# A change to a kernel

A Trainium2 kernel in raw Bass. Each change is traced through the code before it is run; then its result is given, and at the end why.

## The inputs

From the reference program:

~~~python
kernel_name = 'mk_gnn_resnorm_d2_gnn_r8_2a0757'
~~~

The reference program's inputs, by name, type and shape:

~~~text
x: float32 [12500, 128]
src: int32 [200000]
dst: int32 [200000]
edge_attr_128: float32 [200000, 128]
L0_gnn_W_l: float32 [128, 128]
L0_gnn_W_r: float32 [128, 128]
L0_gnn_att: float32 [4, 32]
L0_gnn_bias: float32 [128]
L0_gnn_ln_gamma: float32 [128]
L0_gnn_ln_beta: float32 [128]
L1_gnn_W1: float32 [128, 128]
L1_gnn_b1: float32 [128]
L1_gnn_W2: float32 [128, 128]
L1_gnn_b2: float32 [128]
~~~

## The kernel

This version passes the check below. Parts that the changes do not touch are left out, as marked.

~~~python
from contextlib import ExitStack
import concourse.bass as bass
from concourse import mybir
F32 = mybir.dt.float32
I32 = mybir.dt.int32
ALU = mybir.AluOpType
ACT = mybir.ActivationFunctionType
AX = mybir.AxisListType
P = 128
D = 128
H = 4
C = D // H
T = 8
G = P * T
U = 4
# ... lines 16 to 20 left out
DW = D + H
PITCH = 144
BIG = 2.0 ** 112
GAT_SLOPE, MLP_SLOPE, EPS = 0.2, 0.01, 1e-5
SOFT_LINKS = 5
EXTRA = 0
LAST = 2
# ... lines 28 to 40 stand in the diff
        at = a * (self.c // ring) + b
        return at if self.j is None else self.j * (a * (self.u // ring)) + at
    def at_least(self, n):
        return self.j is not None or self.c >= n
def node_loop(eng, pairs, stages):
    def steps(j, numbers):
        for c in numbers:
            for stage, lag in stages:
                if j is not None or 0 <= c - lag < pairs:
                    stage(Group(j, c - lag, UP))
    steps(None, range(UP))
# ... lines 52 to 74 stand in the diff
            n = max(hi - lo, 0) * width
            while len(pool) < used + n:
                pool.append(eng.alloc_register(f"{tag}_{len(pool)}"))
            regs, used = pool[used:used + n], used + n
            if n:
                eng.load(regs, table[0:1, bass.ds(lo * width if j is None else j * (U * width) + lo * width, n)])
            held.append((lo, width, regs))
        def near(k, g):
# ... lines 83 to 92 stand in the diff
    with eng.While(lambda: eng.snap(n) <= eng.snap(span[1])):
        body()
        eng.reg_add(n, n, 1)
def wait_alone(eng, waits, sem, value):
    eng.wait_ge(sem, value)
    eng.sem_inc(waits, 1)
class Chain:
    def __init__(self, eng, sem):
        self.eng, self.sem, self.base, self.n = eng, sem, 0, 0
    def at(self, base, n=0):
        self.base, self.n = base, n
# ... lines 104 to 106 left out
    def link(self, ins):
        self.mark(ins)
        self.eng.wait_ge(self.sem, self.base + self.n)
def build(nc, a, out, edges, groups, blocks):
    nodes, real = blocks * P, REAL
    pairs = blocks // 2
    assert groups % U == 0 and groups > U and pairs % UP == 0 and pairs > UP
    assert nodes - 2 * UP * P <= real <= nodes - SPAN
    assert edges % T == 0 and 0 < groups * G - edges < G
    ctx = ExitStack()
    with ctx:
        def sb(name, shape, dt=F32):
            return ctx.enter_context(nc.sbuf_tensor(name, shape, dt))
        def pb(name, shape):
            return ctx.enter_context(nc.psum_tensor(name, shape, F32))
        xl_table = nc.dram_tensor("xl_table", (nodes, DW), F32, kind="Internal").ap()
        xr_table = nc.dram_tensor("xr_table", (nodes + P, D), F32, kind="Internal").ap()
# ... lines 124 to 129 stand in the diff
        node_row = sb("node_row", [P, P])
        ids_i = sb("ids_i", [P, blocks], I32)
        node_id = sb("node_id", [P, blocks])
        w_lr = sb("w_lr", [P, 2 * D + H])
        w1, w2 = sb("w1", [P, D]), sb("w2", [P, D])
        att = sb("att", [P, D])
# ... lines 136 to 144 left out
        ends_i = sb("ends_i", [1, 2 * groups], I32)
# ... lines 146 to 148 left out
        spans = sb("spans", [1, 2 * groups], I32)
        starts = sb("starts", [1, groups + EXTRA + 2], I32)
        spots = groups // U + LAST
        homes = sb("homes", [1, spots + 2], I32)
# ... lines 153 to 155 left out
        src_idx = [sb(f"src_idx{s}", [P, T], I32) for s in range(U)]
        dst_near = [sb(f"dst_near{s}", [P, T + 2], I32) for s in range(U)]
        dst_row = [sb(f"dst_row{s}", [P, G + T], I32) for s in range(U)]
        xr_win = [sb(f"xr_win{s}", [P, D]) for s in range(U)]
        xr_more = sb("xr_more", [P, D])
        node_of = [sb(f"node_of{s}", [P, G]) for s in range(2)]
# ... lines 162 to 187 left out
        back = pT1[:, 3 * P:3 * P + 2 * H]
# ... lines 189 to 194 left out
        pool_waits, pe_waits, v_waits, sp_waits, act_waits = (
            nc.alloc_semaphore(n) for n in ("pool_waits", "pe_waits", "v_waits", "sp_waits", "act_waits"))
        sems = {}
        def S(name):
            if name not in sems:
                sems[name] = nc.alloc_semaphore(name)
            return sems[name]
# ... lines 202 to 208 left out
        xl_pair = xl_table.rearrange("(q p b) d -> q p b d", b=2, p=P)
        xl_again = xl_table[:, 0:D].rearrange("(q p b) d -> q p b d", b=2, p=P)
        x1_pair = x1_table.rearrange("(q p b) d -> q p b d", b=2, p=P)
        xr_pairs = xr_table[0:nodes, :].rearrange("(q p b) d -> q p b d", b=2, p=P)
        sums_blocks = sums_table[0:nodes, :].rearrange("(j q p b) k -> j p q b k", q=UP, b=2, p=P)
        def slots(t, width=D):
            flat = t[:, 0:G].bitcast(F32) if t in dst_row else \
                t[:, :, :].rearrange("p t d -> p (t d)") if len(t.shape) == 3 else t[:, :]
            return [flat[:, k:k + 2 * width].rearrange("p (b d) -> p b d", b=2)
                    for k in range(0, G - 2 * width + 1, 2 * width)]
        row_slots = slots(rows[0]) + slots(rows[1]) + slots(rows[2]) + slots(rows[3])
        ring_x, ring_a = row_slots[0:2 * R], row_slots[2 * R:3 * R]
        ring_b = (slots(edge_of[0]) + slots(edge_of[1]))[0:R]
        ring_w = (slots(edge_of[0], DW) + slots(edge_of[1], DW))[0:R]
# ... lines 223 to 232 left out
        with nc.Block() as block:
            @block.sync
            def _(sp):
                for t, n in ((w_lr[:, 0:D], "W_l"), (w_lr[:, DW:DW + D], "W_r")):
                    sp.dma_start(t, a[n]).then_inc(S("products_in"), 16)
                def load(q):
                    if q.at_least(2 * R):
                        sp.wait_ge(S("x_taken"), q.times(1, 1 - 2 * R))
                    s = q.c % (2 * R)
                    sp.dma_start(ring_x[s], x_pair[q.times(1)]).then_inc(S(f"x_in{s}"), 16)
# ... lines 243 to 248 left out
                node_loop(sp, pairs, [(load, 0), (store, 7)])
                for g in range(AHEAD):
                    sp.dma_start(src_idx[g][:, :], bass.AP(a["src"].tensor, g * G, [[T, P], [1, T]]))\
                      .then_inc(S(f"src_in0{g}"), 16)
# ... lines 253 to 256 left out
            def _(pool):
                pool.memset(ident[:, :], 0.0).then_inc(S("ident0"), 1)
                pool.wait_ge(S("ident0"), 1)
                pool.affine_select(out=ident[:, :], in_=ident[:, :], compare_op=ALU.not_equal, fill=1.0,
                                   base=0, pattern=[[-1, P]], channel_multiplier=1).then_inc(S("ident_ready"), 1)
                pool.iota(iota_i[:, :], pattern=[[1, P]], base=0, channel_multiplier=0).then_inc(S("iota_ready"), 1)
                pool.iota(ids_i[:, :], pattern=[[P, blocks]], base=0, channel_multiplier=1)\
                    .then_inc(S("iota_ready"), 1)
                def add_linear(q):
                    pool.wait_ge(S("self_summed"), q.times(1, 1))
                    e_of = e_self_pair[:, q.times(1)]
                    pool.tensor_tensor(e_of, e_of, ring_w[q.c % R][:, :, D:DW], ALU.add).then_inc(S("e_made"), 1)
                node_loop(pool, pairs, [(add_linear, 0)])
            @block.tensor
            def _(pe):
# ... lines 272 to 280 left out
                def product(q):
# ... lines 282 to 288 left out
                    for b in range(2):
                        ins = pe.matmul(lr_bank[q.c % 2][:, b, 0:DW + D], ring_a[q.c % R][:, b, :], w_lr[:, :],
# ... lines 291 to 296 left out
            def _(act):
# ... lines 298 to 302 left out
                ends = a["dst"][1:1 + groups * G].rearrange("(o g e) -> o g e", o=1, e=G)
                end_of = ends_i[:, :].rearrange("o (g k) -> o g k", k=2)
                with nc.allow_non_contiguous_dma(reason="one number of each group"):
                    act.dma_start(end_of[:, :, 0:1], ends[:, :, 0:1]).then_inc(S("ends_in"), 16)
                    act.dma_start(end_of[:, 0:groups - 1, 1:2], ends[:, 0:groups - 1, G - 1:G]).then_inc(S("ends_in"), 16)
# ... lines 308 to 310 left out
                act.dma_start(xr_table[nodes:nodes + P, :], win[:, 0:D]).then_inc(S("pad_out"), 16)
                for first in range(real, nodes, P):
                    n = min(P, nodes - first)
                    act.dma_start(x1_table[first:first + n, :], win[0:n, 0:D]).then_inc(S("pad_out"), 16)
# ... lines 315 to 319 left out
                def copy_out(q):
# ... lines 321 to 325 left out
                    act.activation(ring_w[s], lr_bank[q.c % 2][:, :, 0:DW], ACT.Copy).then_inc(S("xl_ready"), 1)
                    act.activation(xr_pair[:, q.times(1)], lr_bank[q.c % 2][:, :, DW:DW + D], ACT.Copy)\
# ... lines 328 to 335 left out
                act.wait_ge(S("pad_out"), 16 + 16 * -(-(nodes - real) // P))
                act.wait_ge(S("late_in"), 112)
            @block.vector
            def _(v):
# ... lines 340 to 351 left out
                link(v.tensor_reduce(w_lr[:, D:DW], att_part.rearrange("p (h c) -> p h c", h=H), AX.X, ALU.add))
                link(v.tensor_scalar(w_lr[:, D:DW], w_lr[:, D:DW], GAT_SLOPE, None, ALU.mult))
# ... lines 354 to 366 left out
                pair_of = [t[:, :].rearrange("o (g k) -> o g k", k=2) for t in (ends_i, spans)]
                link(v.tensor_copy(spans[:, :], ends_i[:, :]))
# ... lines 369 to 372 left out
                passed, limits, step_on = (prod[:, :, :].rearrange("p t d -> p (t d)")[0:1, k:k + groups + EXTRA] for k in (0, 256, 512))
# ... lines 374 to 378 left out
                v.tensor_scalar(starts[:, 1:groups + EXTRA], passed[:, 0:groups + EXTRA - 1], -float(nodes - P), -1.0,
                                ALU.max, ALU.mult)
                rest = starts[:, groups + EXTRA + 1:groups + EXTRA + 2]
                link(v.tensor_scalar(rest, passed[:, groups + EXTRA - 1:groups + EXTRA], float(real + P - 1), None, ALU.add))
                link(v.tensor_scalar(rest, rest, 7, None, ALU.arith_shift_right))
                link(v.tensor_scalar(starts[:, groups + EXTRA:groups + EXTRA + 1], passed[:, groups + EXTRA - 1:groups + EXTRA],
# ... lines 385 to 391 left out
                v.tensor_scalar(homes[:, 1:spots], passed[:, 0:spots - 1], -float(nodes - SPAN), -1.0, ALU.max, ALU.mult)
# ... lines 393 to 399 left out
                def hidden_self(q):
# ... lines 401 to 403 left out
                    r = lr_bank[q.c % 2][:, :, DW:DW + D]
# ... lines 405 to 415 left out
        end_phase(*[f"src_in0{g}" for g in range(AHEAD)])
        SET = 1864
        room = sums[:, :, :].rearrange("p b k -> p (b k)")
        msets = room[:, 3 * groups * T:3 * groups * T + (1 + LAST) * SET].rearrange("p (f w) -> p f w", w=SET)
        at_x, at_xl, at_sums, at_pair, at_tmp, at_stat = 0, 256, 520, 792, 808, 816
        at_agg, at_self, at_norm, at_out = 840, 1096, 1352, 1608
        def piece(k, at, width=2 * D):
            return msets[:, k, at:at + width]
# ... lines 424 to 426 left out
            return msets[:, k0:k1, at_sums:at_sums + 2 * WC].rearrange("p f (b k) -> p f b k", b=2)
        def pair_of_weights(k0, k1):
            return msets[:, k0:k1, at_pair:at_pair + 4 * H].rearrange("p f (k b) -> p f k b", k=2)
        flat_h = [t[:, :, :].rearrange("p t d -> p (t d)") for t in ph]
        sum_bank = [flat_h[1][:, 0:2 * D], flat_h[1][:, 0:2 * D], flat_h[0][:, 0:2 * D], pT1[:, 0:2 * D]]
        out_of_bank = [flat_h[1][:, 512:512 + 2 * D], flat_h[1][:, 512:512 + 2 * D], flat_h[0][:, 512:512 + 2 * D], pT2[:, 0:2 * D]]
# ... lines 433 to 438 stand in the diff
        def stats_at(k0, k1):
            return msets[:, k0:k1, at_stat:at_stat + 24].rearrange("p f (b s) -> p f b s", b=2)
        def merge_phase(g):
            return 0 if not g.at_least(1) else (g.c - 1) % U + 1
        def merge_of(g):
            return Group(g.j, (g.c - 1) // U, 1)
# ... lines 445 to 447 left out
        def left_over(eng, tag, body, left, size, span=None):
            n, n16 = eng.alloc_register(f"{tag}_n"), eng.alloc_register(f"{tag}_n16")
            if span is None:
                span = [eng.alloc_register(f"{tag}_start"), eng.alloc_register(f"{tag}_count")]
                eng.load(span, left)
            eng.reg_mov(n16, 16)
            def one_window():
                body(span[0], lambda: eng.snap(n, min_val=1, max_val=1 << 20), lambda: eng.snap(n16, min_val=1, max_val=1 << 20))
                eng.reg_add(span[0], span[0], size)
                eng.reg_add(n16, n16, 16)
            further_windows(eng, n, span, one_window)
        def add_up(pe, bank, parts):
            for k, part in enumerate(parts):
                ins = pe.matmul(bank, ident[:, :], part, start=(k == 0), stop=(k == len(parts) - 1))
# ... lines 462 to 504 left out
        def weighted(v, k):
# ... lines 506 to 509 left out
            own = piece(k, at_xl, 2 * DW).rearrange("p (b d) -> p b d", b=2)[:, :, 0:D]
# ... lines 511 to 542 left out
        def load_group(sp, g):
            s = g.c % U
            sp.wait_ge(S("dst_taken0"), g.times(1, 1))
            sp.dma_start(dst_near[s][:, :], bass.AP(a["dst"].tensor, g.times(G), [[T, P], [1, T + 2]]))\
              .then_inc(S(f"near_in0{s}"), 16)
            sp.dma_start(dst_row[s][:, 0:G + 2], bass.AP(a["dst"].tensor, g.times(G), [[0, P], [1, G + 2]]))\
              .then_inc(S(f"row_in0{s}"), 16)
        def load_sources(sp, g):
            s = g.c % U
            sp.wait_ge(S("src_taken0"), g.times(1, 2))
            sp.dma_start(src_idx[s][:, :], bass.AP(a["src"].tensor, g.times(G), [[T, P], [1, T]]))\
              .then_inc(S(f"src_in0{s}"), 16)
        with nc.Block() as block:
            @block.sync
# ... lines 557 to 562 stand in the diff
                def step(g, near):
                    if g.j is None and g.c >= groups:
                        return
                    if merge_phase(g) == 3:
                        m = merge_of(g)
                        sp.load([home], homes[0:1, bass.ds(m.times(1), 1)])
                        wait_alone(sp, sp_waits, S("e_out"), 16)
                        wait_alone(sp, sp_waits, S("m_residual"), m.times(1, 1))
                        load_rows(sp, home, 0, "m_rows_in")
                    s = g.c % U
                    load_group(sp, g)
                    span = near(g)
                    sp.dma_start(xr_win[s][:, :], window(span[0])).then_inc(S(f"xr_in{s}"), 16)
                    sp.reg_mov(base, span[0])
                    def further():
                        sp.reg_add(base, base, P)
                        sp.reg_add(n_more, n_more, 1)
                        wait_alone(sp, sp_waits, S("xr_more_used"), sp.snap(n_more, min_val=1, max_val=1 << 20))
                        sp.dma_start(xr_more[:, :], window(base)).then_inc(S("xr_more_in"), 16)
# ... lines 582 to 588 stand in the diff
                    load_rows(sp, last_homes[k], 1 + k, "last_rows_in")
                for s in range(BACK):
                    sp.wait_ge(S(f"rows_free0{s}"), groups // U + 1)
                    sp.dma_start(src_idx[s][:, :], bass.AP(a["src"].tensor, s * G, [[T, P], [1, T]]))\
# ... lines 593 to 606 stand in the diff
                                                 ("pe_n", "pe_n_hide", "pe_n_in", "pe_n_sum", "pe_n_win"))
                for r in (n_hide, n_in, n_sum, n_win):
                    pe.reg_mov(r, 0)
                count = lambda r: pe.snap(r, min_val=1, max_val=1 << 20)
                pe.sem_inc(S("xr_more_used"), 1)
                pe.sem_inc(S("node_more_used"), 1)
                pe.sem_inc(S("edge_more_used"), 1)
                pe.sem_inc(S("m_residual"), 1)
                def sources(g):
# ... lines 616 to 619 left out
                    for t in range(T):
                        pe.matmul(h[:, t, :], rows[s][:, t, 0:D], ident[:, :], start=(t % 4 == 0), stop=False,
# ... lines 622 to 654 left out
                def sum_up(g, span):
# ... lines 656 to 672 left out
                    if not (g.j is None and g.c + 2 >= groups):
# ... lines 674 to 685 left out
                for _ in range(24):
                    pe.matmul(pA[0][:, 0:P], ident[:, :], ident[:, :], start=True, stop=True)
                pe.matmul(pA[1][:, 256:512], ident[:, :], w_lr[:, 0:256], start=True, stop=True)
                def step(g, near):
                    more = not (g.j is None and g.c >= groups)
                    beyond = not (g.j is None and g.c + 1 >= groups)
                    if not g.at_least(1):
                        turn_pens(g).then_inc(S("first_turned"), 1)
                        sources(g)
                        targets(g, near(g))
                        attend(g)
                    if beyond:
                        sources(g + 1)
                    if more:
                        pe.wait_ge(S("run_ready"), g.times(1, 1))
                        run_h = by_head(run)
                        pe.transpose(pT1[0:H, 0:P], run_h[:, :, T - 1], ident[:, :])
                        pe.transpose(pT1[0:H, P:2 * P], run_h[:, :, 0], ident[:, :]).then_inc(S("ends_across"), 1)
                    if beyond:
                        targets(g + 1, near(g + 1))
                    if more:
                        wait_alone(pe, pe_waits, S("carry_ready"), g.times(1, 1))
                        pe.transpose(back[:, 0:H], carry_f[:, 0:P], ident[0:H, 0:H])
                        pe.transpose(back[:, H:2 * H], carry_b[:, 1:P + 1], ident[0:H, 0:H])\
                          .then_inc(S("carry_back"), 1)
                    if merge_phase(g) == 2:
                        merge_combine(merge_of(g), 0)
                    if g.at_least(1):
                        sum_up(g + -1, near(g + -1))
                    if beyond:
                        attend(g + 1)
                    if not g.at_least(1):
                        turn_pens(g + 1).then_inc(S("first_turned"), 1)
                    if g.at_least(1):
                        pick_last(g + -1)
                    if merge_phase(g) == 3:
                        merge_residual(merge_of(g), 0)
                sweep(pe, groups, step, spans)
            @block.scalar
            def _(act):
                n, n_win, n_out, node = (act.alloc_register(r) for r in ("act_n", "act_n_win", "act_n_out", "act_node"))
                act.reg_mov(n_win, 0)
                act.reg_mov(n_out, 0)
                count = lambda r: act.snap(r, min_val=1, max_val=1 << 20)
                home = act.alloc_register("act_home")
                act.sem_inc(S("x1_out"), 16)
                act.load([home], homes[0:1, 0:1])
# ... lines 733 to 737 left out
                def next_home(m):
                    act.load([home], homes[0:1, bass.ds(m.times(1, 1), 1)])
# ... lines 740 to 745 left out
                def merge_out(m, k, start):
# ... lines 747 to 750 left out
                    act.dma_start(at_rows(x1_table, act, start, D), piece(k, at_out)).then_inc(S("x1_out"), 16)
                zeros = bass.AP(sums_table.tensor, 0, [[WC, P], [P * WC, blocks + 1], [1, WC]])
                act.dma_start(zeros, win[:, :].unsqueeze(1).to_broadcast([P, blocks + 1, WC]))\
                   .then_inc(S("win_out"), 16)
                def relu(g):
                    for half, k in enumerate(range(0, T, 4)):
# ... lines 757 to 763 left out
                def keep(g, span, between):
                    def visit(k):
# ... lines 766 to 770 left out
                        if k == 0 and not (g.j is None and g.c + 2 >= groups):
# ... lines 772 to 775 left out
                        at = act.snap(node, min_val=0, max_val=nodes - 1)
                        act.dma_start(bass.AP(sums_table.tensor, at * WC, [[WC, P], [1, WC]]), win[:, :])\
# ... lines 778 to 794 left out
                def distance(g):
# ... lines 796 to 800 left out
                    ids = dst_row[s][:, 1:1 + G].rearrange("n (p t) -> n p t", t=T)
# ... lines 802 to 807 left out
                def step(g, near):
                    later = not (g.j is None and g.c + 2 >= groups)
                    if not g.at_least(1):
                        for first in (g, g + 1):
                            enlarge(first)
                            distance(first)
                            node_one_hot(first)
                        act.wait_ge(S("first_turned"), 1)
                        take_pens()
                        relu(g)
                    if merge_phase(g) == 1:
                        merge_load(merge_of(g))
                    if merge_phase(g) == 3:
                        merge_scale(merge_of(g), 0)
                    if not (g.j is None and g.c + 1 >= groups):
                        relu(g + 1)
                    if later:
                        distance(g + 2)
                    def exp_now():
                        if not (g.j is None and g.c >= groups):
                            exponentials(g)
                        if merge_phase(g) == 1:
                            merge_exp(merge_of(g), 0, 1)
                        if merge_phase(g) == 2:
                            guess(act, 0, 1, "m_a", merge_of(g).times(1, 1))
                        if merge_phase(g) == 4:
                            guess(act, 0, 1, "m_b", merge_of(g).times(1, 1))
                    if g.at_least(1):
                        keep(g + -1, near(g + -1), exp_now)
                    else:
                        exp_now()
                        act.wait_ge(S("first_turned"), 2)
                        take_pens()
                    if later:
                        node_one_hot(g + 2)
                        enlarge(g + 2)
                    if merge_phase(g) == 4:
                        merge_out(merge_of(g), 0, home)
                        next_home(merge_of(g))
# ... lines 847 to 854 left out
            def _(v):
# ... lines 856 to 860 left out
                for s in range(U):
                    v.sem_inc(S(f"rows_free0{s}"), 1)
# ... lines 863 to 872 left out
                def further_one_hots(g, span):
                    s = g.c % U
                    first, ids = first_node[:, s:s + 1], dst_row[s][:, 1:1 + G].rearrange("n (p t) -> n p t", t=T)
                    def further():
# ... lines 877 to 879 left out
                        v.tensor_scalar(first, first, float(P), None, ALU.add).then_inc(S("more_chain"), 1)
                        v.wait_ge(S("more_chain"), count(n_hide))
                        v.tensor_scalar(in_tiles(node_more), ids, first, None, ALU.is_equal).then_inc(S("node_more_made"), 1)
# ... lines 883 to 906 left out
                def weigh(g):
# ... lines 908 to 910 left out
                    v.tensor_tensor(heads[:, :, :, 0:C], rows[s][:, :, 0:D].rearrange("p t (h c) -> p t h c", h=H),
                                    weights.rearrange("p h t -> p t h").unsqueeze(3).to_broadcast([P, T, H, C]), ALU.mult)\
                     .then_inc(S(f"rows_free0{s}"), 1)
# ... lines 914 to 986 left out
                def clear_neighbours(m):
                    n = (blocks + 1) * P - m.c * clear if m.j is None else clear
                    v.tensor_copy(neigh_t[:, bass.ds(m.times(clear), min(n, clear))], zero[:, :].to_broadcast([P, min(n, clear)]))
                def step(g, near):
                    last = g + -1
                    more = not (g.j is None and g.c >= groups)
                    if not g.at_least(1):
                        prepare(g)
                        first_of(g)
                        first_of(g + 1)
                        further_one_hots(g, near(g))
                    if more:
                        maxima(g)
                    if not (g.j is None and g.c + 1 >= groups):
                        further_one_hots(g + 1, near(g + 1))
                    if g.at_least(1):
                        carry(last)
                    if more:
                        across(g)
                    if not (g.j is None and g.c + 2 >= groups):
                        first_of(g + 2)
                    if g.at_least(1):
                        edge_one_hot(last, near(last))
                    if not (g.j is None and g.c + 1 >= groups):
                        prepare(g + 1)
                    if more:
                        shift(g)
                    phase, m = merge_phase(g), merge_of(g)
                    if phase == 1:
                        merge_in(m, 0, 1)
                    if phase == 2:
                        merge_stats(m, 0, "m_a")
                    if phase == 3:
                        merge_gamma(m, 0)
                        clear_neighbours(m)
                    if phase == 4:
                        merge_stats(m, 0, "m_b")
                    if more:
                        weigh(g)
                    if phase == 1:
                        merge_weigh(m, 0, 1)
                    if phase == 2:
                        merge_root(m, 0, 1, "m_a")
                    if phase == 4:
                        merge_root(m, 0, 1, "m_b")
                sweep(v, groups, step, spans)
# ... lines 1033 to 1037 left out
        end_phase("last_rows_in", "last_sums_in", "x1_out", *[f"src_in1{s}" for s in range(BACK)])
        def of_last(at):
            return msets[:, 1:1 + LAST, at:at + 2 * D]
# ... lines 1041 to 1044 left out
        def row_of(k, at, b):
            return in_two(piece(k, at))[:, b, :]
        with nc.Block() as block:
            @block.tensor
            def _(pe):
# ... lines 1050 to 1056 left out
            def _(act):
                span = [act.alloc_register(f"act0l_{n}") for n in ("start", "count")]
                act.load(span, homes[:, spots:spots + 2])
# ... lines 1060 to 1063 left out
                for f in range(LAST):
                    wait_alone(act, act_waits, S("last_made"), 1 + f)
                    wait_alone(act, act_waits, S("x1_out"), 16 * (spots - LAST + 1 + f))
                    act.dma_start(at_rows(x1_table, act, act_last[f], D), piece(1 + f, at_out)).then_inc(S("x1_out"), 16)
                wait_alone(act, act_waits, S("x1_out"), 16 * spots + 16)
                n64 = act.alloc_register("act_n64")
                act.reg_mov(n64, 64)
                def rest_scales(start, n, n16):
                    load_rows(act, start, 0, "rest_rows_in")
                    load_sums(act, start, 0, "rest_rows_in")
                    wait_alone(act, act_waits, S("rest_rows_in"), act.snap(n64, min_val=64, max_val=1 << 20))
# ... lines 1075 to 1085 left out
                    act.dma_start(at_rows(x1_table, act, start, D), piece(0, at_out)).then_inc(S("rest_out"), 16)
# ... lines 1087 to 1089 left out
            def _(v):
                last = Chain(v, S("last_chain"))
                def inverse_root(tag, after):
# ... lines 1093 to 1098 left out
                    last.link(v.tensor_tensor(st[:, :, :, 11], st[:, :, :, 9], st[:, :, :, 9], ALU.mult))
                    last.link(v.scalar_tensor_tensor(st[:, :, :, 11], st[:, :, :, 11], -0.5, st[:, :, :, 8], ALU.mult, ALU.mult))
                    last.link(v.scalar_tensor_tensor(st[:, :, :, 9], st[:, :, :, 11], 1.5, st[:, :, :, 9], ALU.add, ALU.mult))
                v.wait_ge(S("last_sums_in"), 16 * LAST)
                weights_in(v, 1, 1 + LAST, last.link).then_inc(S("last_exp_in"), 1)
                v.wait_ge(S("last_exp"), 1)
                weights_out(v, 1, 1 + LAST, last.link)
                for k in range(1, LAST):
                    weighted(v, k)
                last.link(weighted(v, LAST))
                last.link(v.tensor_tensor(of_last(at_agg), of_last(at_agg), of_last(at_self), ALU.add))
                last.link(v.tensor_tensor(of_last(at_agg), of_last(at_agg), of_last(at_norm), ALU.add))
# ... lines 1111 to 1114 left out
                last.link(ins)
# ... lines 1116 to 1118 left out
                last.link(ins)
# ... lines 1120 to 1147 left out
        rooms = room
        dst_all = rooms[:, groups * T:2 * groups * T].bitcast(I32).rearrange("p (g t) -> p g t", t=T)
# ... lines 1150 to 1153 left out
        attr = [dst_row[s][:, 0:G].bitcast(F32).rearrange("p (t d) -> p t d", t=T) for s in range(U)]
# ... lines 1155 to 1159 left out
        out_slot = [relu_h[0][:, t, :] for t in range(2)]
        windows = groups + EXTRA
        left = starts[:, windows:windows + 2]
        def in_range(g, n):
            return g.j is not None or 0 <= g.c < n
        with nc.Block() as block:
# ... lines 1166 to 1171 stand in the diff
                def load(g, parts=P):
                    s = g.c % U
                    sp.wait_ge(S("neigh_summed"), g.times(1, 1))
                    if g.at_least(BACK):
                        sp.dma_start(src_idx[s][:, :], bass.AP(a["src"].tensor, g.times(G), [[T, P], [1, T]]))\
                          .then_inc(S(f"src_in1{s}"), 16)
                    src = bass.AP(a["edge_attr"].tensor, g.times(G * D), [[T * D, parts], [1, T * D]])
                    sp.dma_start(attr[s][0:parts].rearrange("p t d -> p (t d)"), src).then_inc(S(f"attr_in{s}"), 16)
                def load_window(k, start):
                    wait_alone(sp, sp_waits, S("x1_used"), k.times(1, 1))
                    sp.dma_start(x1_slot[k.c % U], rows_of(start)).then_inc(S(f"x1_in{k.c % U}"), 16)
                def step(g, near):
                    if in_range(g, groups):
# ... lines 1185 to 1204 stand in the diff
                pe.reg_mov(n_sum, 0)
                pe.sem_inc(S("neigh_summed"), U)
                def visit(bank, s, one_hot):
                    for k, m in enumerate((attr[s], rows[s][:, :, 0:D])):
                        for t in range(T):
                            ins = pe.matmul(bank, m[:, t, :], one_hot[:, t, :], start=(k == 0 and t == 0),
# ... lines 1211 to 1214 left out
                def sum_group(g, span):
                    s = g.c % U
                    def further():
                        pe.reg_add(n_sum, n_sum, 1)
                        pe.wait_ge(S("again_made"), pe.snap(n_sum, min_val=1, max_val=1 << 20))
# ... lines 1220 to 1225 left out
                    visit(banks[s], s, edge_buf[s]).then_inc(S("neigh_summed"), 1)
# ... lines 1227 to 1243 left out
                def step(g, near):
                    for stage, lag in ((across, 0), (up, 1), (down, 2)):
                        if in_range(g + -lag, windows):
                            stage(g + -lag)
                    if in_range(g, groups):
                        sum_group(g, near(0, g))
                walk(pe, "pe1", groups, step, BACK, EXTRA, [(spans, 2, 0, groups)])
# ... lines 1251 to 1259 left out
            def _(act):
                act.sem_inc(S("normed"), 1)
                act.sem_inc(S("rows_out"), 32)
                def out_rows(start):
                    at = act.snap(start, min_val=0, max_val=nodes - P)
                    return bass.AP(out.tensor, at * D, [[D, P], [1, D]])
# ... lines 1266 to 1286 left out
                def step(g, near):
                    if in_range(g, windows):
                        add_b1(g)
                    if in_range(g + -1, windows):
                        finish(g + -1, near(0, g + -1)[0])
                walk(act, "act1", groups, step, 1, EXTRA, [(starts, 1, 1, windows)])
                wait_alone(act, act_waits, S("rows_out"), 16 * windows + 32)
# ... lines 1294 to 1308 left out
            def _(v):
                n, at, n_sum = (v.alloc_register(r) for r in ("v1_n", "v1_at", "v1_n_sum"))
                v.reg_mov(n_sum, 0)
                count = lambda: v.snap(n_sum, min_val=1, max_val=1 << 20)
# ... lines 1313 to 1320 left out
                def nodes_from(first):
                    return neigh_t[:, bass.ds(v.snap(first, min_val=0, max_val=nodes - 1), P)]
# ... lines 1323 to 1325 left out
                def rel_of(g):
                    return rel_all[:, bass.ds(g.times(1), 1), :].rearrange("p g t -> p (g t)")
                def mark(g):
                    v.wait_ge(S("neigh_summed"), g.times(1, 1))
                    one_hot(edge_buf[g.c % U], rel_of(g)).then_inc(S("edge_made"), 1)
                def mark_further(g, span):
                    def further():
                        v.reg_add(n_sum, n_sum, 1)
                        v.reg_add(at, at, P)
# ... lines 1335 to 1338 left out
                        v.tensor_tensor(nodes_from(at), nodes_from(at), more_bank, ALU.add).then_inc(S("more_added"), 1)
# ... lines 1340 to 1342 left out
                    v.reg_mov(at, span[0])
                    further_windows(v, n, span, further)
                def add(g, span):
                    v.wait_ge(S("neigh_summed"), g.times(1, U + 1))
# ... lines 1347 to 1373 left out
                def step(g, near):
                    if in_range(g, groups):
                        mark(g)
                    if in_range(g + -2, windows):
                        leaky(g + -2)
                    if in_range(g + -3, windows):
                        stats(g + -3)
                        invert(g + -3)
                    if in_range(g + -LAG, groups):
                        add(g + -LAG, near(1, g + -LAG))
                    if in_range(g + -1, windows):
                        h_in(g + -1, near(2, g + -1)[0])
                    if in_range(g, groups):
                        mark_further(g, near(0, g))
                walk(v, "v1", groups, step, BACK, EXTRA, [(spans, 2, 0, groups), (spans, 2, LAG, groups), (starts, 1, 1, windows)])
# ... lines 1389 to 1404 left out
def kernel(**inputs):
# ... lines 1406 to 1409 left out
    src, dst = np.asarray(inputs["src"]), np.asarray(inputs["dst"])
    n, edges = x.shape[0], src.shape[0]
    blocks = -(-(n + 1) // (2 * UP * P)) * 2 * UP
    groups = -(-edges // (U * G)) * U
# ... lines 1414 to 1422 left out
    for name, of in (("W_l", "L0_gnn_W_l"), ("W_r", "L0_gnn_W_r"), ("bias", "L0_gnn_bias"), ("gamma", "L0_gnn_ln_gamma"),
                     ("beta", "L0_gnn_ln_beta"), ("W1", "L1_gnn_W1"), ("b1", "L1_gnn_b1"), ("W2", "L1_gnn_W2"),
                     ("b2", "L1_gnn_b2")):
# ... lines 1426 to 1433 left out
~~~

## The check

Each version is built for the chip and then run in the instruction-level simulator with its race detector on. The run must end, and the outputs must be finite and agree with the reference within bounds. A version can fail by a data race, a semaphore race, a deadlock, NaN or inf, wrong values, a read of memory that it has not written, or a refusal by the build. The simulator fills memory that was never written with NaN and refuses most reads of bytes that still belong to an earlier tile.

## Change 1, to the kernel above

~~~diff
--- before.py
+++ after.py
@@ -28,13 +28,15 @@
 REAL = 12500
 SPAN = 2 * P
 LAG = 1
+FETCH = 8
+BY_SP = ((132, 0, 8), (184, 5, 8))
 BACK = 3
 AHEAD = 1
 class Group:
-    def __init__(self, j, c, u=U):
-        self.j, self.c, self.u = j, c, u
+    def __init__(self, j, c, u=U, part=None):
+        self.j, self.c, self.u, self.part = j, c, u, part
     def __add__(self, n):
-        return Group(self.j, self.c + n, self.u)
+        return Group(self.j, self.c + n, self.u, self.part)
     def times(self, a, b=0):
         return a * self.c + b if self.j is None else self.j * (self.u * a) + (a * self.c + b)
     def use(self, a, b, ring=U):
@@ -52,23 +54,30 @@
     with eng.Fori(0, pairs // UP - 1) as j:
         steps(j, range(UP, 2 * UP))
     steps(None, range(pairs, pairs + max(lag for _, lag in stages)))
-def sweep(eng, groups, step, ends=None, layer=0, back=1):
-    def part(tag, j, first, steps, lo, n):
-        regs = []
-        if ends is not None:
-            regs = [eng.alloc_register(f"ends{layer}_{tag}_{k}") for k in range(2 * n)]
-            eng.load(regs, ends[0:1, bass.ds(2 * first if j is None else j * (2 * U), 2 * n)])
+def turns(eng, lo, hi, stops, turn):
+    for part, stop in enumerate(sorted(stops)):
+        with eng.Fori(lo, stop) as j:
+            turn(j, part)
+        lo = stop
+    with eng.Fori(lo, hi) as j:
+        turn(j, len(stops))
+def sweep(eng, groups, step, ends=None, layer=0, back=1, stops=()):
+    pool = []
+    def part(j, first, steps, lo, n, turn_part=None):
+        while len(pool) < 2 * n:
+            pool.append(eng.alloc_register(f"ends{layer}_{len(pool)}"))
+        regs = pool[0:2 * n]
+        eng.load(regs, ends[0:1, bass.ds(2 * first if j is None else j * (2 * U), 2 * n)])
         for c in steps:
-            step(Group(j, c), lambda g: (regs[2 * (g.c - lo)], regs[2 * (g.c - lo) + 1]))
-    part("head", None, 0, range(back), 0, max(2, back))
-    with eng.Fori(0, groups // U - 1) as j:
-        part("body", j, 0, range(back, U + back), 0, U + max(2, back))
+            step(Group(j, c, part=turn_part), lambda g: (regs[2 * (g.c - lo)], regs[2 * (g.c - lo) + 1]))
+    part(None, 0, range(back), 0, max(2, back))
+    turns(eng, 0, groups // U - 1, stops, lambda j, k: part(j, 0, range(back, U + back), 0, U + max(2, back), k))
     base = groups - U
-    part("tail", None, base, range(base + back, groups + back), base, U)
-def walk(eng, tag, groups, step, back, extra=0, wants=()):
+    part(None, base, range(base + back, groups + back), base, U)
+def walk(eng, tag, groups, step, back, extra=0, wants=(), stops=()):
     loops = (groups - back) // U
     pool = []
-    def part(j, steps, last):
+    def part(j, steps, last, turn_part=None):
         held, used = [], 0
         for table, width, lag, limit in wants:
             lo, hi = max(steps[0] - lag, 0), min(last - lag, limit)
@@ -83,10 +92,9 @@
             lo, width, regs = held[k]
             return regs[(g.c - lo) * width:(g.c - lo + 1) * width]
         for c in steps:
-            step(Group(j, c), near)
+            step(Group(j, c, part=turn_part), near)
     part(None, range(back), back)
-    with eng.Fori(0, loops) as j:
-        part(j, range(back, back + U), back + U)
+    turns(eng, 0, loops, stops, lambda j, k: part(j, range(back, back + U), back + U, k))
     part(None, range(back + U * loops, groups + extra + back), groups + extra + back)
 def further_windows(eng, n, span, body):
     eng.reg_mov(n, 1)
@@ -124,6 +132,14 @@
         sums_table = nc.dram_tensor("sums_table", (nodes + P, WC), F32, kind="Internal").ap()
         e_table = nc.dram_tensor("e_table", (nodes, H), F32, kind="Internal").ap()
         x1_table = nc.dram_tensor("x1_table", (nodes, D), F32, kind="Internal").ap()
+        stops, last = [], 0
+        for g, lo, hi in BY_SP:
+            last += -(-P * (hi - lo) // (FETCH * U))
+            stops.append(last)
+            assert (last + 1) * U <= g < groups - U
+        fetched = FETCH * U * last
+        assert fetched < groups * T
+        stage = [nc.dram_tensor(f"stage{k}", (fetched, w), F32, kind="Internal").ap() for k, w in ((0, DW), (1, D))]
         rows = [sb(f"rows{s}", [P, T, PITCH]) for s in range(U)]
         ident = sb("ident", [P, P])
         iota_i = sb("iota_i", [P, P], I32)
@@ -433,6 +449,33 @@
         def at_rows(table, eng, start, width):
             at = eng.snap(start, min_val=0, max_val=nodes - SPAN)
             return bass.AP(table.tensor, at * width, [[2 * width, P], [1, 2 * width]])
+        fetch_idx = room[0:1, 0:fetched].bitcast(I32)
+        fetches = [FETCH * U * (hi - lo) for lo, hi in zip([0] + stops, stops)]
+        tiles_of_sp = {g: (lo, hi) for g, lo, hi in BY_SP}
+        idx_loads = sum(1 + (P * (hi - lo) % (FETCH * U) > 0) for _, lo, hi in BY_SP)
+        def load_fetch_idx(sp):
+            for part, (g, lo, hi) in enumerate(BY_SP):
+                at, n = ([0] + stops)[part] * FETCH * U, P * (hi - lo)
+                sp.dma_start(fetch_idx[:, at:at + n].rearrange("o (p t) -> o p t", t=hi - lo),
+                             bass.AP(a["src"].tensor, g * G + lo, [[G, 1], [T, P], [1, hi - lo]])).then_inc(S("fetch_idx_in"), 16)
+                if at + n < stops[part] * FETCH * U:
+                    sp.dma_start(fetch_idx[:, at + n:stops[part] * FETCH * U],
+                                 bass.AP(a["src"].tensor, 0, [[G, 1], [1, stops[part] * FETCH * U - at - n]]))\
+                      .then_inc(S("fetch_idx_in"), 16)
+        def fetch_rows(sp, regs, table, layer, width, g, back, part):
+            at = FETCH * back
+            sp.load(regs, fetch_idx[0:1, bass.ds(g.times(FETCH, -at), FETCH)])
+            for i in range(FETCH):
+                row = sp.snap(regs[i], min_val=0, max_val=nodes - 1)
+                sp.dma_start(bass.AP(stage[layer].tensor, g.times(FETCH * width, (i - at) * width), [[width, 1], [1, width]]),
+                             bass.AP(table.tensor, row * width, [[width, 1], [1, width]])).then_inc(S(f"staged{layer}{part}{i % 4}"), 16)
+        def bring_staged(pool, layer, width, g):
+            s, (lo, hi), part = g % U, tiles_of_sp[g], list(tiles_of_sp).index(g)
+            at, n = ([0] + stops)[part] * FETCH * U, hi - lo
+            for i in range(4):
+                pool.wait_ge(S(f"staged{layer}{part}{i}"), 16 * fetches[part] // 4)
+            pool.dma_start(rows[s][:, lo:hi, 0:width], bass.AP(stage[layer].tensor, at * width, [[n * width, P], [width, n], [1, width]]))\
+                .then_inc(S(f"gathered{layer}{s}"), 16 * n)
         def load_rows(eng, start, k, landed):
             for at, table, width in ((at_x, a["x"], D), (at_xl, xl_table, DW), (at_pair + 2 * H, e_table, H)):
                 eng.dma_start(piece(k, at, 2 * width), at_rows(table, eng, start, width)).then_inc(S(landed), 16)
@@ -557,6 +600,8 @@
             def _(sp):
                 base, n, n_more, home = (sp.alloc_register(r) for r in ("sp_base", "sp_n", "sp_n_more", "sp_home"))
                 sp.reg_mov(n_more, 0)
+                fetch_regs = [sp.alloc_register(f"sp_fetch{i}") for i in range(FETCH)]
+                load_fetch_idx(sp)
                 def window(first):
                     rows_at = sp.snap(first, min_val=0, max_val=nodes - 1)
                     return bass.AP(xr_table.tensor, rows_at * D, [[D, P], [1, D]])
@@ -582,7 +627,10 @@
                     further_windows(sp, n, span, further)
                     if not (g.j is None and g.c + AHEAD >= groups):
                         load_sources(sp, g + AHEAD)
-                sweep(sp, groups, step, spans)
+                    if g.part is not None and g.part < len(BY_SP):
+                        sp.wait_ge(S("fetch_idx_in"), 16 * idx_loads)
+                        fetch_rows(sp, fetch_regs, xl_table, 0, DW, g, 1, g.part)
+                sweep(sp, groups, step, spans, stops=stops)
                 last_homes = [sp.alloc_register(f"sp_home{k}") for k in range(LAST)]
                 sp.load(last_homes, homes[0:1, spots - LAST:spots])
                 for k in range(LAST):
@@ -593,14 +641,27 @@
                       .then_inc(S(f"src_in1{s}"), 16)
             @block.gpsimd
             def _(pool):
-                with pool.Fori(0, groups // U) as j:
+                def turn(j, skip=None):
                     for s in range(U):
-                        wait_alone(pool, pool_waits, S(f"src_in0{s}"), j * 16 + 16)
+                        lo, hi = tiles_of_sp[skip] if skip is not None and skip % U == s else (T, T)
+                        if (lo, hi) != (0, T):
+                            wait_alone(pool, pool_waits, S(f"src_in0{s}"), j * 16 + 16)
                         wait_alone(pool, pool_waits, S(f"rows_free0{s}"), j + 1)
-                        for t in range(T):
+                        for t in [t for t in range(T) if not lo <= t < hi]:
                             pool.indirect_dma_start(rows[s][:, t, 0:DW], None, xl_table[:, :],
                                                     bass.IndirectOffsetOnAxis(ap=src_idx[s][:, t:t + 1], axis=0))\
                                 .then_inc(S(f"gathered0{s}"), 16)
+                        if hi > lo:
+                            pool.wait_ge(S(f"rows_free0{s}"), skip // U + 1)
+                            bring_staged(pool, 0, DW, skip)
+                first = 0
+                for skip in tiles_of_sp:
+                    with pool.Fori(first, skip // U) as j:
+                        turn(j)
+                    turn(skip // U, skip)
+                    first = skip // U + 1
+                with pool.Fori(first, groups // U) as j:
+                    turn(j)
             @block.tensor
             def _(pe):
                 n, n_hide, n_in, n_sum, n_win = (pe.alloc_register(r) for r in
@@ -1166,6 +1227,7 @@
             @block.sync
             def _(sp):
                 sp.dma_start(dst_all, bass.AP(a["dst"].tensor, 1, [[T, P], [G, groups], [1, T]])).then_inc(S("dsts_in"), 16)
+                fetch_regs = [sp.alloc_register(f"sp1_fetch{i}") for i in range(FETCH)]
                 def rows_of(start):
                     at = sp.snap(start, min_val=0, max_val=nodes - P)
                     return bass.AP(x1_table.tensor, at * D, [[D, P], [1, D]])
@@ -1185,20 +1247,35 @@
                         load(g, P if g.j is not None else min(P, -(-(edges - g.c * G) // T)))
                     if in_range(g + -2, windows):
                         load_window(g + -2, near(0, g + -2)[0])
-                walk(sp, "sp1", groups, step, BACK, EXTRA, [(starts, 1, 2, windows)])
+                    if g.part is not None and g.part < len(BY_SP):
+                        fetch_rows(sp, fetch_regs, x1_table, 1, D, g, BACK, g.part)
+                walk(sp, "sp1", groups, step, BACK, EXTRA, [(starts, 1, 2, windows)], stops)
                 def load_left(start, n, n16):
                     wait_alone(sp, sp_waits, S("left_done"), n())
                     sp.dma_start(x1_slot[0], rows_of(start)).then_inc(S("left_in"), 16)
                 left_over(sp, "sp1l", load_left, left, P)
             @block.gpsimd
             def _(pool):
-                with pool.Fori(0, groups // U) as j:
+                def turn(j, skip=None):
                     for s in range(U):
-                        wait_alone(pool, pool_waits, S(f"src_in1{s}"), j * 16 + 16)
-                        for t in range(T):
+                        lo, hi = tiles_of_sp[skip] if skip is not None and skip % U == s else (T, T)
+                        if (lo, hi) != (0, T):
+                            wait_alone(pool, pool_waits, S(f"src_in1{s}"), j * 16 + 16)
+                        for t in [t for t in range(T) if not lo <= t < hi]:
                             pool.indirect_dma_start(rows[s][:, t, 0:D], None, x1_table[:, :],
                                                     bass.IndirectOffsetOnAxis(ap=src_idx[s][:, t:t + 1], axis=0))\
                                 .then_inc(S(f"gathered1{s}"), 16)
+                        if hi > lo:
+                            pool.wait_ge(S("neigh_summed"), skip + 1)
+                            bring_staged(pool, 1, D, skip)
+                first = 0
+                for skip in tiles_of_sp:
+                    with pool.Fori(first, skip // U) as j:
+                        turn(j)
+                    turn(skip // U, skip)
+                    first = skip // U + 1
+                with pool.Fori(first, groups // U) as j:
+                    turn(j)
             @block.tensor
             def _(pe):
                 n, n_sum = pe.alloc_register("pe1_n"), pe.alloc_register("pe1_n_sum")
~~~

### Trace

1. Hunks in order.
 - Constants FETCH and BY_SP; `Group` gains `part`.
 - `turns`; `sweep` pools its registers and splits its loop at `stops`; `walk` is split likewise.
 - `build` computes `stops`, `fetched`, and two DRAM tables `stage0` and `stage1`.
 - Helpers: `fetch_idx` in `room[0:1, 0:fetched]`, `load_fetch_idx`, `fetch_rows`, `bring_staged`; semaphores `fetch_idx_in` and `staged{layer}{part}{i}`.
 - Layer 0 SP: index loads and row fetches. Layer 0 Pool: one Fori becomes Fori, single turn, Fori, single turn, Fori; one `src_in0` wait becomes conditional.
 - Layer 1 SP and Pool: the same on `x1_table`, with a `neigh_summed` wait.

2. The numbers. Entry (132,0,8) gives 128*8/32 = 32 trips; (184,5,8) gives 128*3/32 = 12. So `stops` = [32, 44] and `fetched` = 1408. The assert needs 33*4 = 132 <= 132 and 45*4 = 180 <= 184; both hold. `g < groups - U` needs at least 192 groups; then `fetched < groups * T` holds (1408 < 1536). The line that sets the edge count is printed: 200000 edges give 196 groups.

3. `turns`: Fori(0,32) carries part 0, Fori(32,44) part 1, and the remainder part 2. `g.part < len(BY_SP)` excludes part 2; head and tail have part None. `j` stays absolute, so each `j * (2 * U)` load reads the same spans as before. The `sweep` pool needs 4, 12 and 8 registers for head, body and tail; 12 replace 24. Each part reloads before its steps, and `window` goes through `snap`. SP adds 8 fetch registers per layer, a net growth of 4 against the savings. No stale value appears in the printed uses.

4. Fetch positions, layer 0, back 1: `g.times(FETCH, -at)` with c = 1..4 gives 32j + 0, 8, 16, 24. At j = 0 these are 0..31; at j = 31, 992..1023; at j = 32, 1024 onward; at j = 43 the last is 1407. Layer 1 has c = 3..6 and `at` = 24, giving the same positions. The stage offset is (32j + 8c + i - at)*width, so row k lands at stage row k.

5. Do the positions match the edges? `load_fetch_idx` puts src[g*G + lo + p*T + t] at `at + p*(hi - lo) + t`. `bring_staged` reads stage row `at + p*n + t` into `rows[s][p, lo+t]`. The ordinary gather uses src_idx[p,t] = src[g*G + p*T + t]. They agree. Both destinations are slot 0 (132 % 4 = 184 % 4 = 0), and widths 132 and 128 fit within PITCH 144.

6. Staged counts: part 0 has 1024 DMAs, 256 per semaphore, 4096 in total; the wait is 16*1024//4 = 4096. Part 1 has 96 per semaphore, 1536, and the wait is 1536. Each waits for the full total, so an intermediate value cannot satisfy it. `idx_loads` = 2 because neither remainder is positive; the wait is 32. `gathered` receives 128 from one DMA, or 5*16 + 48 = 128. The Trainium skill's DMA page says that for a larger multiple of 16 the excess is added by Pool, so the full total still means all bytes landed. This closes.

7. Does `fetch_idx` survive until layer 1? It occupies partition 0 of the first `groups*T` columns. `dst_all` begins at `groups*T` and `msets` at `3*groups*T`; both are clear of it. The placement of `rel_all` is left out, so nothing is concluded against it.

8. Could it hang? SP completes part 0 at layer 0 step g = 128, while Pool first needs it at group 132. SP's step 128 needs nothing from Pool's group 132. In layer 1 the last part-0 step is g = 130, whose load waits `neigh_summed` >= 131, meaning group 126 summed. Part 1 ends at group 176 or 178, before 184. No cycle is found.

9. Is slot 0 of `rows` free when staged data arrives? In layer 0 `rows_free00` must reach 34 for group 132: one initial increment plus 33 `weigh` calls, the last for group 128. In layer 1, `neigh_summed` >= 133 is U = 4 plus groups 0..128. This replaces the ordering formerly inherited through `src_in1`. It closes for `rows`.

10. What went with the conditional wait? `if (lo, hi) != (0, T): wait_alone(pool, pool_waits, S(f"src_in0{s}"), j * 16 + 16)` skips the wait for group 132, value 34*16 = 544. Yet `load_sources(sp, g + AHEAD)` still issues the DMA of group 132 into `src_idx[0]`, unchanged. Who then observes that DMA before the next write to `src_idx[0]`, group 136?

11. Group 136's load waits `src_taken0` >= 138; the increments of that semaphore are left out. In the printed code the only in-loop waiter on `src_in00` is Pool. Its previous value was 528 (j = 32) and its next is 560 (j = 34), after group 136's load is already required. Group 132's rows now come through `staged00*`, none of which says anything about `src_in00`. So rows can be gathered, used and freed without the completion of that index load being known.

12. Does one SP queue order the two writes? The Trainium skill's DMA page says descriptors start in order but a later one may finish its write before an earlier one, and that the completion semaphore is the ordering available. The passing code follows this elsewhere: ACT waits on `x1_out` before each overlapping `x1_table` write from its own queue. So loads 132 and 136 are two unordered writes to the same `src_idx[0]` bytes.

13. Layer 1 repeats it. `load` for group 132 writes `src_idx[0]` after `neigh_summed` >= 133, and Pool skips `src_in10` at 544. Group 136's load waits `neigh_summed` >= 137, meaning group 132 summed; that sum needs `gathered10`, which came from staged data. Every printed link avoids `src_in10`, so the hole here does not depend on the left-out `src_taken0`.

14. Group 184 has (5,8), so it keeps its `src_in` wait and its index load stays observed. The final value of `src_idx[0]` read at j = 34 waits for 560, which requires both loads to be complete, but that does not fix which wrote last.

15. Operands: the row DMAs are DRAM to DRAM from SP, the staged loads are plain SWDGE, and partitions come from dim 0. All are legal. Ranked: the unordered double write of `src_idx[0]`, at groups 132 and 136, comes first; the hidden room layout is only an open point. The forecast is a data race, with the doubt that the detector might treat one queue's writes as ordered or that a left-out wait covers layer 0.

Verdict before the run: it fails with a data race (chance of passing: 36 in 100).

### Result

The version passed the check. It also gave the right result on a Trainium2 chip.

## Why change 1 passed

A near version failed with a semaphore race:

~~~text
SemaphoreRace: Pool (I-6726) clears semaphore 137:staged020 from 384 to 0 but is not ordered after these increments of it, which may then land after it:
  SP (I-2673) (incremented it to 16)
  SP (I-2717) (incremented it to 32)
  SP (I-2813) (incremented it to 48)
  SP (I-2857) (incremented it to 64)
  SP (I-2981) (incremented it to 80)
  SP (I-3025) (incremented it to 96)
  SP (I-3119) (incremented it to 112)
  SP (I-3163) (incremented it to 128)
~~~

From that version to this one (the hunks that bear on the fault; 2 others are left out):

~~~diff
--- before.py
+++ after.py
@@ -133,8 +133,11 @@
         e_table = nc.dram_tensor("e_table", (nodes, H), F32, kind="Internal").ap()
         x1_table = nc.dram_tensor("x1_table", (nodes, D), F32, kind="Internal").ap()
-        turns_by_sp = (groups - U) // U * U
-        fetched = FETCH * turns_by_sp
-        staged_rows = sum(P * (hi - lo) for _, lo, hi in BY_SP)
-        assert staged_rows <= fetched <= groups * T
+        stops, last = [], 0
+        for g, lo, hi in BY_SP:
+            last += -(-P * (hi - lo) // (FETCH * U))
+            stops.append(last)
+            assert (last + 1) * U <= g < groups - U
+        fetched = FETCH * U * last
+        assert fetched < groups * T
         stage = [nc.dram_tensor(f"stage{k}", (fetched, w), F32, kind="Internal").ap() for k, w in ((0, DW), (1, D))]
         rows = [sb(f"rows{s}", [P, T, PITCH]) for s in range(U)]
@@ -448,16 +451,16 @@
             return bass.AP(table.tensor, at * width, [[2 * width, P], [1, 2 * width]])
         fetch_idx = room[0:1, 0:fetched].bitcast(I32)
-        stops = [32, 45]
-        fetches = [FETCH * U * (hi - lo) for lo, hi in zip([0] + stops, stops + [turns_by_sp // U])]
+        fetches = [FETCH * U * (hi - lo) for lo, hi in zip([0] + stops, stops)]
         tiles_of_sp = {g: (lo, hi) for g, lo, hi in BY_SP}
+        idx_loads = sum(1 + (P * (hi - lo) % (FETCH * U) > 0) for _, lo, hi in BY_SP)
         def load_fetch_idx(sp):
-            at = 0
-            for g, lo, hi in BY_SP:
-                n = P * (hi - lo)
+            for part, (g, lo, hi) in enumerate(BY_SP):
+                at, n = ([0] + stops)[part] * FETCH * U, P * (hi - lo)
                 sp.dma_start(fetch_idx[:, at:at + n].rearrange("o (p t) -> o p t", t=hi - lo),
                              bass.AP(a["src"].tensor, g * G + lo, [[G, 1], [T, P], [1, hi - lo]])).then_inc(S("fetch_idx_in"), 16)
-                at += n
-            sp.dma_start(fetch_idx[:, at:fetched], bass.AP(a["src"].tensor, 0, [[G, 1], [1, fetched - at]]))\
-              .then_inc(S("fetch_idx_in"), 16)
+                if at + n < stops[part] * FETCH * U:
+                    sp.dma_start(fetch_idx[:, at + n:stops[part] * FETCH * U],
+                                 bass.AP(a["src"].tensor, 0, [[G, 1], [1, stops[part] * FETCH * U - at - n]]))\
+                      .then_inc(S("fetch_idx_in"), 16)
         def fetch_rows(sp, regs, table, layer, width, g, back, part):
             at = FETCH * back
@@ -629,6 +628,6 @@
                     if not (g.j is None and g.c + AHEAD >= groups):
                         load_sources(sp, g + AHEAD)
-                    if g.part is not None:
-                        sp.wait_ge(S("fetch_idx_in"), 16 * (len(BY_SP) + 1))
+                    if g.part is not None and g.part < len(BY_SP):
+                        sp.wait_ge(S("fetch_idx_in"), 16 * idx_loads)
                         fetch_rows(sp, fetch_regs, xl_table, 0, DW, g, 1, g.part)
                 sweep(sp, groups, step, spans, stops=stops)
@@ -1248,5 +1248,5 @@
                     if in_range(g + -2, windows):
                         load_window(g + -2, near(0, g + -2)[0])
-                    if g.part is not None:
+                    if g.part is not None and g.part < len(BY_SP):
                         fetch_rows(sp, fetch_regs, x1_table, 1, D, g, BACK, g.part)
                 walk(sp, "sp1", groups, step, BACK, EXTRA, [(starts, 1, 2, windows)], stops)
~~~

The easiest place to break is the loop piece after the last stop. `turns` runs it as part `len(stops)`, here 2, and `bring_staged` waits only for the parts of the two `BY_SP` entries. `if g.part is not None and g.part < len(BY_SP):` keeps SP from issuing row fetches there. Pool itself waits for the full totals of the other parts (4096 and 1536), so each staging DMA has a waiter.

The near version had `if g.part is not None:`. Its message names `staged020`: layer 0, part 2, `i % 4` = 0. A step adds two increments of 16, a turn eight, so 384 is 24 increments over three turns. The eight SP instructions listed match one loop body. With its stops at 32 and 45, that makes 48 turns, hence 196 groups. No wait covered those increments, so Pool's clear was not ordered after them. The rule, that a clear must be ordered after the increments, comes from the message. The same condition in layer 1 is closed too; its failure was not run.

The skipped `src_in` waits for group 132 did no harm in the run that passed, and the message of the near version does not name them. What the checker used to order those loads is not shown.

The trace in hindsight. Steps 11 to 13 went wrong. Step 11 was right that the `staged00*` counts say nothing about that load, but it concluded that rows can be used "without the completion of that index load being known"; step 13 took the fact that "Every printed link avoids `src_in10`" for a hole. The forecast in step 15 rests on these. Both steps assumed that only a load's own semaphore can show that it landed. Step 12 quoted the DMA page on data descriptors but passed over the same page's rule: a semaphore increment is a strongly ordered write, landing after every earlier write from that SDMA engine.

In layer 1, `load` issues the 128-partition `attr` DMA on SP straight after `src_idx`. Both use 16 engines, so a full `attr_in0` count implies that the index load landed. `visit` reads `attr[s]`, so the sum of group 132 likely depends on that count. In layer 0, `load_group(sp, g)` follows the index load on SP in the same way. The waits are not printed, so this is likely rather than shown.

Step 3 quoted the condition excluding part 2 without seeing that unawaited fetches would fail there.

To carry over. When a loop is split so that extra DMAs run in some pieces, check that each piece's semaphore has a waiter for its full total before the clear. When a wait on one DMA is dropped, check whether a later DMA issued by the same engine and using the same DMA engines is waited for in full, since its increment lands after the earlier writes.
